# Graph attention layer followed by a quantised graph convolution

A Trainium2 kernel in raw Bass, and a series of changes to it. Each change is traced through the code, then its result is given.

The assertion `HT == 8` fixes N = 2048, so NT = 16, UG = 4, NG = 8 and RING = 8. The attention layer runs in units, each one pair of heads (`pair`) against one half of the nodes (`f`), and each unit has four groups of four key tiles per head. For every group and head the ScalarE writes the first `ACT_OF[f][g * HP + h]` mask tiles of slot `f * UG + g` and `own_masks` on the VectorE writes the rest; `adjacency` then ANDs the slot with the transposed adjacency, and the TensorE multiplies it with the staged values. The semaphores `masks_made` and `act_masks` count finished tiles per engine, `masks_ready` releases a group to the TensorE, and `mask_free` hands the slot back. Group 0 of unit 0 is made early from `early2`, inside the first phase, because this phase carves up `region` from `16384 // RING` on, past slot 0.

## The inputs

The reference program's inputs, by name, type and shape:

~~~text
x: float32 [2048, 512]
adj: float32 [2048, 2048]
L0_gnn_W_seq: float32 [512, 512]
L0_gnn_a1: float32 [32]
L0_gnn_a2: float32 [32]
L0_gnn_W_out: float32 [512, 512]
L0_gnn_b_out: float32 [512]
L1_gnn_adj_scaling_factor: float32 []
L1_gnn_weight: float32 [512, 512]
L1_gnn_wgt_alpha: float32 []
L1_gnn_act_alpha: float32 []
L1_gnn_act_alpha2: float32 []
~~~

## The kernel

This version passes the check below. Parts that the changes do not touch are left out, as marked.

~~~python
from contextlib import ExitStack
from types import SimpleNamespace
import concourse.bass as bass
from concourse import mybir
F32 = mybir.dt.float32
F16 = mybir.dt.float16
FP8 = mybir.dt.float8e4
U8 = mybir.dt.uint8
U32 = mybir.dt.uint32
ALU = mybir.AluOpType
ACT = mybir.ActivationFunctionType
AX_X = mybir.AxisListType.X
AX_XY = mybir.AxisListType.XY
RMAX = bass.bass_isa.ReduceOp.max
RADD = bass.bass_isa.ReduceOp.add
P = 128
SLOPE = 0.2
EPS = 1e-5
ACT_LEVELS = 15.0
WGT_LEVELS = 7.0
MAGIC = 1.5 * 2.0 ** 23
SHARP = 2.0 ** 100
ONE8 = 0x38
MONE8 = 0xB8
TWO8 = 0x40
H_SCALE = 2.0 ** 8
W_TOP = 2.0 ** 4
V_TOP = 2.0 ** 15
DEN_TOP = 2.0 ** 8
def gat_block_kernel(nc, x, adj, w_seq, a1, a2, w_out, b_out, adj_sf, w_l1, wgt_alpha, act_alpha, act_alpha2, out):
    N, D = x.shape
    DH = a1.shape[0]
    H = D // DH
    NT = N // P
    KC = D // P
    HP = 2
    NPAIR = H // HP
    NHALF = 2
    HN = N // NHALF
    HT = HN // P
    C = DH + 1
    HC = 2 * 2 * C
    WA = D + 2 * H
    JG = 4
    UG = NT // JG
    NG = HP * UG
    RING = NHALF * UG
    BODY = 2 * NHALF
    NU = NPAIR * NHALF
    HB = 4
    XG = 2
    XT = slice(XG * JG, XG * JG + JG)
    ACT_OF = [[2, 2, 3, 4, 0, 0, 4, 4], [3, 3, 3, 4, 0, 0, 4, 3]]
    ACT_PAIR = sum(sum(of) for of in ACT_OF)
    DVE_PAIR = NHALF * NG * JG - ACT_PAIR
    assert all(len(of) == NG and sum(of[HP * XG:HP * XG + HP]) == 0 for of in ACT_OF) and HT == 8 and N % (4 * P) == 0
    with ExitStack() as ctx:
        def sb(name, shape, dt):
            return ctx.enter_context(nc.sbuf_tensor(name, shape, dt))
        adjT = sb("adjT", [P, NT, N], U8)
        seqh = sb("seqh", [P, NT, H, DH], F32)
        region = sb("region", [P, 16384], F32)
        vparts = sb("vparts", [P, 2, NT, HP * HC], F16)
        s1row = sb("s1row", [P, NHALF, HP, HN], F32)
        wout16 = sb("wout16", [P, KC, 2, D], F16)
        wq = sb("wq", [P, KC, D], F16)
        vtmp = sb("vtmp", [P, 2, NT, HP, C], F32)
        sums = sb("sums", [P, 2, HT, HP, 2, C], F32)
        comb = sb("comb", [P, HT, HP, C], F32)
        rden = sb("rden", [P, HT, HP], F32)
        identf = sb("identf", [P, P], F32)
        identh = sb("identh", [P, P], F16)
        brow = sb("brow", [P, D], F32)
        s12 = sb("s12", [P, NT, 2 * H], F32)
        expab = sb("expab", [P, 2, NT, H], F32)
        denab = sb("denab", [P, 2, NT, H], F32)
        uvals = sb("uvals", [P, NT, H, 2], F32)
        tmpn = sb("tmpn", [P, NT, H], F32)
        tmps = sb("tmps", [P, NT, H], F32)
        negs2 = sb("negs2", [P, 2, HP, NT], F32)
        sharp2 = sb("sharp2", [P, 2, HP, NT], F32)
        early2 = sb("early2", [P, 2, HP, JG], F32)
        s1T = sb("s1T", [P, NT // 4, P], F32)
        maxes = sb("maxes", [P, H], F32)
        gmaxes = sb("gmaxes", [P, H], F32)
        deg = sb("deg", [P, NT], F32)
        empty = sb("empty", [P, NT], F32)
        fscale = sb("fscale", [P, NT], F32)
        par = sb("par", [P, 40], F32)
        lnst = sb("lnst", [P, 2, 6], F32)
        lnmv = sb("lnmv", [P, 2, 2], F32)
        lnve = sb("lnve", [P, 2], F32)
        lnrs = sb("lnrs", [P, 2], F32)
        lnrq = sb("lnrq", [P, 2], F32)
        lnnm = sb("lnnm", [P, 2], F32)
        def carver(start):
            at = [start]
            def carve(n):
                at[0] += n
                assert at[0] <= 16384
                return region[:, at[0] - n:at[0]]
            return carve
        masks8 = region[:].bitcast(U8).rearrange("p (s h t n) -> p s h t n", s=RING, h=HP, t=JG)
        masks = region[:].bitcast(FP8).rearrange("p (s h t n) -> p s h t n", s=RING, h=HP, t=JG)
        masksw = region[:].bitcast(U32).rearrange("p (s h t n) -> p s h t n", s=RING, h=HP, t=JG)
        adjTw = adjT[:].rearrange("p t n -> p (t n)").bitcast(U32).rearrange("p (t n) -> p t n", t=NT)
        adjT8 = adjT[:].rearrange("p t n -> p (t n)").bitcast(FP8).rearrange("p (t n) -> p t n", t=NT)
        diffw = wout16[:].rearrange("p c l n -> p (c l n)").bitcast(U32).rearrange("p (h t n) -> p h t n", h=HP, t=JG)
        diff = wout16[:].rearrange("p c l n -> p (c l n)").bitcast(FP8).rearrange("p (h t n) -> p h t n", h=HP, t=JG)
        carve = carver(16384 // RING)
        adjf = carve(2 * N).rearrange("p (b n) -> p b n", b=2)
        adjb = carve(N).bitcast(F16).rearrange("p (b n) -> p b n", b=2)
        xs = carve(2 * D).rearrange("p (b n) -> p b n", b=2)
        hf = carve(2 * D).rearrange("p (b n) -> p b n", b=2)
        h16 = carve(2 * D).bitcast(F16).rearrange("p (b l n) -> p b l n", b=2, l=2)
        wseq = carve(KC * WA).rearrange("p (c n) -> p c n", c=KC)
        wseq16 = carve(KC * WA).bitcast(F16).rearrange("p (c l n) -> p c l n", c=KC, l=2)
        hT = vtmp[:].rearrange("p a t h c -> p (a t h c)")[:, 0:HB * D].bitcast(F16).rearrange(
            "p (b l c n) -> p b l c n", b=HB, l=2, c=KC)
        vflat = vparts[:].rearrange("p a b c -> p (a b c)")
# ... lines 121 to 140 left out
        bank = [ctx.enter_context(nc.psum_tensor(f"bank{i}", [P, 512], F32)) for i in range(8)]
        bank16 = [b[:].bitcast(F16).rearrange("p (t n) -> p t n", t=8) for b in bank]
        def pc(name):
            i = PAR.index(name)
            return par[:, i:i + 1]
        PAR = """adj_sf wgt_alpha act_alpha act_alpha2 minus_half minus_one minus_magic one w1_sum w1_total w1_nmean
# ... lines 147 to 161 left out
        s = SimpleNamespace(**{n: ctx.enter_context(nc.semaphore(n)) for n in names})
        x_in = [ctx.enter_context(nc.semaphore(f"x_in{b}")) for b in range(2)]
        adj_in = [ctx.enter_context(nc.semaphore(f"adj_in{b}")) for b in range(2)]
        s1row_in = [ctx.enter_context(nc.semaphore(f"s1row_in{f}")) for f in range(NHALF)]
        out_done = [ctx.enter_context(nc.semaphore(f"out_done{b}")) for b in range(4)]
        s1_dram = nc.dram_tensor("s1_rows", (H, N), F32, kind="Internal").ap()
        def settled(eng):
            eng.sem_inc(s.gate)
        block = ctx.enter_context(nc.Block())
        A_STEPS = NT + 3
        SCORE_STEPS = [u + (4 if u < NT // 2 else 3 if u < NT - 2 else 2) for u in range(NT)]
        S1T_STEPS = [SCORE_STEPS[4 * c + 3] + 1 for c in range(NT // 4)]
        def score_tiles(step):
            return [u for u in range(NT) if SCORE_STEPS[u] == step]
        C_STEPS = NT + 8
        EARLY = {NT + 1: [(0, 8)], NT + 2: [(1, 9)], NT + 3: [(0, 10), (2, 8)], NT + 4: [(1, 11), (3, 8)],
                 NT + 5: [(2, 12), (0, 12)], NT + 6: [(3, 13), (1, 13)], NT + 7: [(0, 14), (2, 14)]}
        @block.sync
        def _(sp):
# ... lines 181 to 195 left out
            def store_s1(c):
                sp.wait_ge(s.s1T_copied, c + 1)
                for g in range(4):
                    t = 4 * c + g
                    sp.dma_start(s1_dram[:, t * P:(t + 1) * P], s1T[2 * H * g:2 * H * g + H, c, :]).then_inc(s.s1_stored, 16)
            def row_load(f, pair):
                src = s1_dram[bass.ds(pair * HP, HP), f * HN:(f + 1) * HN]
                sp.dma_start(s1row[:, f, :, :], src.partition_broadcast(P)).then_inc(s1row_in[f], 16)
            for f in range(NHALF):
                for c in (2 * f, 2 * f + 1):
                    store_s1(c)
                sp.wait_ge(s.s1_stored, 16 * 8 * (f + 1))
                row_load(f, 0)
            with sp.Fori(1, NPAIR) as pair:
                for f in range(NHALF):
                    sp.wait_ge(s.masks_ready, pair * (2 * NG) + (f - 1) * NG)
                    row_load(f, pair)
            sp.dma_start(brow[:], b_out.rearrange("(a n) -> a n", a=1).broadcast_to((P, D))).then_inc(s.brow_in, 16)
            sp.wait_ge(s.masks_ready, (NU - 1) * NG)
# ... lines 215 to 228 left out
        def _(pool):
# ... lines 230 to 251 left out
            def value_products():
                pool.wait_ge(s.wseq_scaled, 1)
                pool.wait_ge(s.arow_in, 32)
                wv = wseq[:, :, 0:D].rearrange("p c (h d) -> p c h d", h=H)
                for c in range(KC):
                    ins = pool.tensor_tensor(prods[1][:, c], wv[:, c], arow[:, 1:2, :].to_broadcast([P, H, DH]), ALU.mult)
                ins.then_inc(s.prod1, 1)
            links = [0]
            def link(ins):
                links[0] += 1
                ins.then_inc(s.param_chain, 1)
                pool.wait_ge(s.param_chain, links[0])
            def weight_scale():
                link(pool.tensor_scalar(pc("w1_var"), pc("w1_sstot"), 1.0 / (D * D - 1), None, ALU.mult))
                link(pool.tensor_tensor(pc("w1_rstd"), pc("w1_var"), pc("minus_half"), ALU.pow))
                link(pool.tensor_tensor(pc("r_wa"), pc("wgt_alpha"), pc("minus_one"), ALU.pow))
                pool.tensor_scalar(pc("w1_scale"), pc("w1_rstd"), pc("r_wa"), WGT_LEVELS, ALU.mult, ALU.mult
                                   ).then_inc(s.w1_scale_ready, 1)
            def layer2_scalars():
                pool.wait_ge(s.par_in, 64)
                link(pool.tensor_tensor(pc("r_aa"), pc("act_alpha"), pc("minus_one"), ALU.pow))
                link(pool.tensor_scalar(pc("quant_scale"), pc("r_aa"), ACT_LEVELS, None, ALU.mult))
                link(pool.tensor_tensor(pc("r_aa2"), pc("act_alpha2"), pc("minus_one"), ALU.pow))
                link(pool.tensor_scalar(pc("deltas"), pc("act_alpha"), pc("wgt_alpha"), 1.0 / WGT_LEVELS, ALU.mult, ALU.mult))
                link(pool.tensor_tensor(pc("sup_scale"), pc("deltas"), pc("r_aa2"), ALU.mult))
                link(pool.tensor_tensor(pc("r_sf"), pc("adj_sf"), pc("minus_one"), ALU.pow))
                link(pool.tensor_scalar(pc("sf_sf"), pc("r_sf"), pc("adj_sf"), -1.0 / ACT_LEVELS, ALU.mult, ALU.mult))
                pool.tensor_tensor(pc("out_scale"), pc("sf_sf"), pc("act_alpha2"), ALU.mult).then_inc(s.params_ready, 1)
# ... lines 280 to 298 left out
            VC = 3
            def stage_s2(pair, buf):
                heads = bass.ds(pair * HP, HP)
                pool.tensor_copy(negs2[:, buf].rearrange("p h t -> p t h"), tmpn[:, :, heads]).then_inc(s.s2_staged, 1)
                pool.tensor_copy(sharp2[:, buf].rearrange("p h t -> p t h"), tmps[:, :, heads]).then_inc(s.s2_staged, 1)
            def difference(unit, f):
                pool.wait_ge(s.masks_ready, unit * NG + HP * (XG + 1))
                if not isinstance(unit, int) or unit > 0:
                    pool.wait_ge(s.mask_free, unit * UG + (RING - UG + XG + 1))
                    settled(pool)
                for h in range(HP):
                    ins = pool.tensor_tensor(diffw[:, h], masksw[:, f * UG + XG, h],
                                             adjTw[:, XG * JG:(XG + 1) * JG, f * HN // 4:(f + 1) * HN // 4],
                                             ALU.add)
                ins.then_inc(s.diff_ready, 1)
            def stage_values(pair, buf, groups):
                heads = bass.ds(pair * HP, HP)
                if groups[0] == 0 and (not isinstance(pair, int) or pair > 0):
                    pool.wait_ge(s.staged, pair * UG)
                    settled(pool)
                parts = vparts[:, buf].rearrange("p t (h a l c) -> p a l t h c", h=HP, a=2, l=2)
# ... lines 320 to 322 left out
                for g in groups:
                    tiles = slice(g * JG, (g + 1) * JG)
                    for a in range(2):
                        factor = expab[:, a, tiles, heads].unsqueeze(3).to_broadcast([P, JG, HP, DH])
                        pool.tensor_tensor(vtmp[:, a, tiles, :, 0:DH], seqh[:, tiles, heads, :], factor, ALU.mult)
                        pool.tensor_tensor(parts[:, a, 0, tiles, :, 0:DH], seqh[:, tiles, heads, :], factor,
                                           ALU.mult).then_inc(s.value_chain, 1)
                    pool.wait_ge(s.value_chain, pair * (VC * UG) + (g * VC + 2))
                    settled(pool)
                    pool.tensor_tensor(parts[:, 0, 1, tiles], vtmp[:, 0, tiles], parts[:, 0, 0, tiles],
                                       ALU.subtract).then_inc(s.value_chain, 1)
                    pool.tensor_tensor(parts[:, 1, 1, tiles], vtmp[:, 1, tiles], parts[:, 1, 0, tiles],
                                       ALU.subtract).then_inc(s.staged, 1)
            def combine(unit, pair, f, stages=(0, 1, 2)):
                heads = bass.ds(pair * HP, HP)
                if 0 in stages:
                    pool.wait_ge(s.evac_done, unit * HT + 2 * HT)
# ... lines 340 to 363 left out
            with pool.Fori(0, NPAIR // 2 - 1) as body:
                for w in range(2):
                    pair = body * 2 + w
                    combine(pair * NHALF, pair, 0)
                    difference(pair * NHALF + 2, 0)
                    combine(pair * NHALF + 1, pair, 1)
                    stage_s2(pair + 2, w)
                    stage_values(pair + 2, w, range(UG // 2))
                    difference(pair * NHALF + 3, 1)
                    stage_values(pair + 2, w, range(UG // 2, UG))
            for unit in range(NU - BODY, NU - 1):
                combine(unit, unit // NHALF, unit % NHALF)
                if unit + 2 < NU:
                    difference(unit + 2, unit % NHALF)
            def hidden_low(t):
                pool.wait_ge(s.hid_high, t + 1)
                if t >= 2:
                    pool.wait_ge(s.hidp_ready, t - 1)
                pool.tensor_tensor(hid16[:, t % 2, 1], seqh[:, t].rearrange("p h d -> p (h d)"), hid16[:, t % 2, 0],
                                   ALU.subtract).then_inc(s.hid_low, 1)
# ... lines 384 to 407 left out
        def _(act):
            for t in range(A_STEPS):
# ... lines 410 to 429 left out
                if t == NT:
                    act.wait_ge(s1row_in[0], 16)
                    act.wait_ge(s.early_s2, 1)
                    for h in range(HP):
                        for jt in range(ACT_OF[0][h]):
                            act.activation(masks[:, 0, h, jt, :], s1row[:, 0, h, :], ACT.Sigmoid, bias=early2[:, 1, h, jt:jt + 1],
                                           scale=SHARP, saturate=False).then_inc(s.act_masks, 1)
# ... lines 437 to 445 left out
            def act_unit(unit, s1_count, s2_count, w, f, first=0):
                act.wait_ge(s1row_in[f], s1_count)
                act.wait_ge(s.s2_staged, s2_count)
                for g in range(first, UG):
                    if g == XG:
                        continue
                    act.wait_ge(s.mask_free, unit * UG + (g + 1))
                    settled(act)
                    for h in range(HP):
                        for jt in range(ACT_OF[f][g * HP + h]):
                            act.activation(masks[:, f * UG + g, h, jt, :], s1row[:, f, h, :], ACT.Sigmoid,
                                           bias=sharp2[:, w, h, g * JG + jt:g * JG + jt + 1], scale=SHARP,
# ... lines 458 to 465 left out
            def hidden_high(t):
                act.wait_ge(s.r_free, NU if t < HT else NU + 1)
                if t >= 2:
                    act.wait_ge(s.hidp_ready, t - 1)
                    act.wait_ge(s.hid_low, t - 1)
                act.activation(hid16[:, t % 2, 0], seqh[:, t].rearrange("p h d -> p (h d)"), ACT.Copy).then_inc(s.hid_high, 1)
            act.wait_ge(s.zback_ready, 1)
            act.wait_ge(s.mask_free, RING + (NU - 1) * UG + XG + 1)
            act.activation(wout16[:, :, 0, :], wout, ACT.Copy, scale=pc("wo_scale")).then_inc(s.wo_high, 1)
            act.wait_ge(s.w1_in, 16)
# ... lines 476 to 484 left out
            for t in range(C_STEPS):
# ... lines 486 to 507 left out
                if 0 <= u < NT:
                    act.wait_ge(s.us_up, u + 1)
                    if u // JG == XG:
                        act.activation(supq[:, u, :], us[:, u % 2, :], ACT.Identity, bias=pc("half_magic"),
                                       scale=-0.5).then_inc(s.sup_ready, 1)
# ... lines 513 to 522 left out
        def _(dve):
            links = [0]
            def link(ins):
                links[0] += 1
                ins.then_inc(s.ws_chain, 1)
                dve.wait_ge(s.ws_chain, links[0])
            def scale_weights():
                dve.wait_ge(s.wseq_in, 16)
                dve.tensor_reduce(pc("ws_part"), wseq[:, :, 0:D], AX_XY, ALU.max, apply_absolute_value=True
                                  ).then_inc(s.ws_part_ready, 1)
                dve.wait_ge(s.ws_max_ready, 1)
                link(dve.tensor_scalar(pc("ws_c"), pc("ws_max"), 1e-30, None, ALU.max))
                link(dve.reciprocal(pc("ws_r"), pc("ws_c")))
                dve.tensor_scalar(pc("ws_back"), pc("ws_c"), 1.0 / (W_TOP * H_SCALE), None, ALU.mult)
                dve.tensor_scalar(wseq[:, :, 0:D], wseq[:, :, 0:D], pc("ws_r"), W_TOP, ALU.mult, ALU.mult
                                  ).then_inc(s.wseq_scaled, 1)
            def weights_low():
                dve.wait_ge(s.wseq_high, 1)
                dve.tensor_tensor(wseq16[:, :, 1, 0:D], wseq[:, :, 0:D], wseq16[:, :, 0, 0:D], ALU.subtract
                                  ).then_inc(s.wseq_split, 1)
            def times_a1():
                dve.wait_ge(s.arow_in, 32)
                dve.wait_ge(s.wseq_scaled, 1)
                wv = wseq[:, :, 0:D].rearrange("p c (h d) -> p c h d", h=H)
                for c in range(KC):
                    ins = dve.tensor_tensor(prods[0][:, c], wv[:, c], arow[:, 0:1, :].to_broadcast([P, H, DH]), ALU.mult)
                ins.then_inc(s.prod0, 1)
            def score_columns(a):
                dve.wait_ge((s.prod0, s.prod1)[a], 1)
                for c in range(KC):
                    ins = dve.tensor_reduce(wseq[:, c, D + a * H:D + (a + 1) * H], prods[a][:, c], AX_X, ALU.add)
                ins.then_inc(s.wa_summed, 1)
            def split_score_columns():
                dve.wait_ge(s.wa_summed, 2)
                dve.tensor_copy(wseq16[:, :, 0, D:WA], wseq[:, :, D:WA]).then_inc(s.wa_high, 1)
                dve.wait_ge(s.wa_high, 1)
                dve.tensor_tensor(wseq16[:, :, 1, D:WA], wseq[:, :, D:WA], wseq16[:, :, 0, D:WA], ALU.subtract
                                  ).then_inc(s.wa_ready, 1)
            def quantise_weights():
                dve.wait_ge(s.w1_scale_ready, 1)
                dve.tensor_scalar(w1raw, w1raw, pc("w1_nmean"), pc("w1_scale"), ALU.add, ALU.mult).then_inc(s.w1_chain, 1)
                dve.wait_ge(s.w1_chain, 1)
                dve.tensor_scalar(w1raw, w1raw, -WGT_LEVELS, WGT_LEVELS, ALU.max, ALU.min).then_inc(s.w1_chain, 1)
                dve.wait_ge(s.w1_chain, 2)
                dve.tensor_scalar(wqflat, w1raw, MAGIC, -MAGIC, ALU.add, ALU.add).then_inc(s.wq_ready, 1)
            def statistics(t):
                b = t % 2
                dve.wait_ge(x_in[b], 16 * (t // 2 + 1))
                dve.bn_stats(lnst[:, b, :], xs[:, b, :]).then_inc(s.bn_done, 1)
                dve.wait_ge(s.bn_done, t + 1)
                if t >= 2:
                    dve.wait_ge(s.nm_ready, t - 1)
                dve.bn_aggr(lnmv[:, b, :], lnst[:, b, :]).then_inc(s.stats_ready, 1)
            def own_masks(unit, w, f, g, h, early=False):
                for jt in range(ACT_OF[f][g * HP + h], JG):
                    dve.tensor_scalar(masks8[:, f * UG + g, h, jt, :], s1row[:, f, h, :],
                                      early2[:, 0, h, jt:jt + 1] if early else negs2[:, w, h, g * JG + jt:g * JG + jt + 1],
                                      float(TWO8 if g == XG else ONE8), ALU.is_ge, ALU.mult).then_inc(s.masks_made, 1)
            for t in range(A_STEPS):
                b = t % 2
                if t == 0:
                    statistics(0)
                if t + 1 < NT:
                    statistics(t + 1)
                if t == 0:
                    scale_weights()
                if t == 1:
                    times_a1()
                    weights_low()
                u = t - 3
                if 0 <= u < NT:
                    dve.wait_ge(s.seqp_ready, u + 1)
                    dve.tensor_scalar(seqh[:, u].rearrange("p h d -> p (h d)"), bank[2 + u % 2][:], pc("ws_back"), None,
                                      ALU.mult).then_inc(s.seq_done, 1)
                for u in score_tiles(t - 1):
                    dve.wait_ge(s.scorep_ready, u + 1)
                    dve.tensor_scalar(s12[:, u, :], bank[4 + 3 * (u % 2)][:, 0:2 * H], pc("ws_back"), None,
                                      ALU.mult).then_inc(s.score_done, 1)
                if t == NT - 2:
                    s2e = s12[:, 0:JG, H:H + HP].rearrange("p t h -> p h t")
                    dve.tensor_scalar(early2[:, 0], s2e, -1.0, None, ALU.mult)
                    dve.tensor_scalar(early2[:, 1], s2e, SHARP, None, ALU.mult).then_inc(s.early_s2, 1)
                if t < NT:
                    dve.wait_ge(s.adj_cast, t + 1)
                    dve.tensor_scalar(empty[:, t:t + 1], deg[:, t:t + 1], 0.5, None, ALU.is_lt).then_inc(s.empty_done, 1)
                    dve.wait_ge(s.empty_done, t + 1)
                    dve.tensor_scalar(adjb[:, b, :], adjb[:, b, :], empty[:, t:t + 1], None, ALU.add).then_inc(s.adj_fixed, 1)
                u = t - 1
                if 0 <= u < NT:
                    dve.wait_ge(s.hTp_ready, u + 1)
                    if u >= HB:
                        dve.wait_ge(s.scorep_ready, u - HB + 1)
                    dve.tensor_copy(hT[:, u % HB].rearrange("p l c n -> p (l c) n"), bank16[u % 2]).then_inc(s.hT_ready, 1)
                    dve.wait_ge(s.adjp_hi, u + 1)
                    columns = slice(u * P, (u + 1) * P)
                    dve.tensor_scalar(adjT[:, XT, columns], bank16[6][:, 0:JG], float(TWO8), None, ALU.mult)
                    dve.tensor_scalar(adjT[:, 12:16, columns], bank16[6][:, JG:8], float(MONE8), None, ALU.mult
                                      ).then_inc(s.adjT_hi, 1)
                if t == NT + 1:
                    dve.wait_ge(s1row_in[0], 16)
                    for h in range(HP):
                        own_masks(0, 0, 0, 0, h, early=True)
                if t == 2:
                    score_columns(0)
                if t == 3:
                    score_columns(1)
                    split_score_columns()
            dve.sem_inc(s.evac_done, HT)
            s1 = s12[:, :, 0:H]
            s2 = s12[:, :, H:2 * H]
            dve.wait_ge(s.score_done, NT)
            dve.tensor_reduce(maxes[:], s2.rearrange("p t h -> p h t"), AX_X, ALU.max).then_inc(s.maxes_ready, 1)
            dve.tensor_scalar(tmpn[:], s2, -1.0, None, ALU.mult).then_inc(s.negs2_ready, 1)
            dve.tensor_scalar(tmps[:], s2, SHARP, None, ALU.mult).then_inc(s.negs2_ready, 1)
            dve.tensor_scalar(pc("v_bound"), pc("ws_c"), float(D), 1.0, ALU.mult, ALU.max).then_inc(s.prep_chain, 1)
            dve.wait_ge(s.gmax_ready, 1)
            s2max = gmaxes[:].unsqueeze(1).to_broadcast([P, NT, H])
            dve.tensor_tensor(expab[:, 0], s2, s2max, ALU.subtract).then_inc(s.prep_chain, 1)
            dve.tensor_tensor(tvals, s1, s2max, ALU.add).then_inc(s.prep_chain, 1)
            dve.wait_ge(s.prep_chain, 3)
            dve.tensor_scalar(expab[:, 1], expab[:, 0], SLOPE, None, ALU.mult).then_inc(s.prep_dve, 1)
            dve.tensor_scalar(uvals[:, :, :, 0], tvals, 0.0, 1.0 - SLOPE, ALU.min, ALU.mult)
            dve.tensor_scalar(uvals[:, :, :, 1], tvals, 0.0, SLOPE - 1.0, ALU.max, ALU.mult).then_inc(s.prep_dve, 1)
            dve.reciprocal(pc("v_r"), pc("v_bound")).then_inc(s.prep_chain, 1)
            dve.wait_ge(s.prep_exp, 1)
            dve.wait_ge(s.prep_chain, 4)
            dve.tensor_scalar(denab[:], expab[:], DEN_TOP, None, ALU.mult).then_inc(s.vals_ready, 1)
            dve.wait_ge(s.vals_ready, 1)
            dve.tensor_scalar(expab[:], expab[:], pc("v_r"), V_TOP, ALU.mult, ALU.mult).then_inc(s.prep_chain, 1)
            dve.wait_ge(s.prep_chain, 5)
            for ab in (expab, denab):
                dve.tensor_scalar(ab[:, 0, XT], ab[:, 0, XT], 0.5, None, ALU.mult)
                ins = dve.tensor_scalar(ab[:, 1, XT], ab[:, 1, XT], -0.5, None, ALU.mult)
            ins.then_inc(s.vals_ready, 1)
            def split_wout():
                dve.wait_ge(s.wout_in, 16)
                dve.tensor_reduce(pc("wo_part"), wout, AX_XY, ALU.max, apply_absolute_value=True).then_inc(s.wo_part_ready, 1)
                dve.wait_ge(s.wo_max_ready, 1)
                link(dve.tensor_scalar(pc("wo_c"), pc("wo_max"), 1e-30, None, ALU.max))
                link(dve.reciprocal(pc("wo_r"), pc("wo_c")))
                dve.tensor_scalar(pc("z_back"), pc("wo_c"), pc("v_bound"), DEN_TOP / (V_TOP * W_TOP), ALU.mult, ALU.mult)
                dve.tensor_scalar(pc("wo_scale"), pc("wo_r"), W_TOP, None, ALU.mult).then_inc(s.zback_ready, 1)
            def split_wout_low():
                dve.wait_ge(s.wo_high, 1)
                dve.scalar_tensor_tensor(wout16[:, :, 1, :], wout, pc("wo_scale"), wout16[:, :, 0, :], ALU.mult, ALU.subtract
                                         ).then_inc(s.wo_ready, 1)
            def layer2_scales():
                dve.wait_ge(s.params_ready, 1)
                link(dve.tensor_scalar(fscale[:], empty[:], -1.0, 1.0, ALU.mult, ALU.add))
                dve.tensor_scalar(fscale[:], fscale[:], pc("out_scale"), None, ALU.mult)
                dve.wait_ge(s.brow_in, 16)
                dve.tensor_scalar(brow[:], brow[:], -1.0, None, ALU.add)
            def adjacency(pair, f, g, h):
                n = g * HP + h
                acts = f * sum(ACT_OF[0]) + sum(ACT_OF[f][:n + 1])
                dve.wait_ge(s.masks_made, pair * DVE_PAIR + (f * NG + n + 1) * JG - acts)
                dve.wait_ge(s.act_masks, pair * ACT_PAIR + acts)
                dve.tensor_tensor(masksw[:, f * UG + g, h], masksw[:, f * UG + g, h],
                                  adjTw[:, g * JG:(g + 1) * JG, f * HN // 4:(f + 1) * HN // 4],
                                  ALU.bitwise_and).then_inc(s.masks_ready, 1)
            def evacuate(unit, f, it):
                if it < HT - 1:
                    dve.wait_ge(s.bank_full, unit * (HT - 1) + (it + 1))
                else:
                    dve.wait_ge(s.mask_free, unit * UG + (UG + RING))
                dve.tensor_reduce(sums[:, f, it].rearrange("p h a c -> p (h a) c"),
                                  bank[it][:, 0:HP * HC].rearrange("p (k l c) -> p k c l", k=HP * 2, l=2),
                                  AX_X, ALU.add).then_inc(s.evac_done, 1)
            def reciprocals(unit):
                dve.wait_ge(s.comb_add, unit + 1)
                dve.reciprocal(rden[:], comb[:, :, :, DH]).then_inc(s.rden_done, 1)
            def unit_masks(unit, pair, w, f, evac, recip):
                dve.wait_ge(s1row_in[f], pair * 16 + 16)
                dve.wait_ge(s.s2_staged, pair * 2 + 2)
                for g in range(UG):
                    its = iter(range(HT)) if g == evac else iter(())
                    def two_evacuations():
                        for it in (next(its, None), next(its, None)):
                            if it is not None:
                                evacuate(unit - 1, 1 - f, it)
                    dve.wait_ge(s.mask_free, unit * UG + (g + 1))
                    own_masks(unit, w, f, g, 0)
                    if g == evac and (not isinstance(unit, int) or unit > 1):
                        dve.wait_ge(s.r_free, unit - 1)
                    two_evacuations()
                    if recip and f == 0 and g == XG:
                        reciprocals(unit - 2)
                    own_masks(unit, w, f, g, 1)
                    two_evacuations()
                    adjacency(pair, f, g, 0)
                    two_evacuations()
                    adjacency(pair, f, g, 1)
                    two_evacuations()
                    if recip and f == 1 and g == 0:
                        reciprocals(unit - 2)
            adjacency(0, 0, 0, 0)
            adjacency(0, 0, 0, 1)
            dve.wait_ge(s.s2_staged, 2)
            dve.wait_ge(s.mask_free, UG)
            for h in range(HP):
                own_masks(0, 0, 0, 1, h)
                own_masks(0, 0, 0, XG, h)
            for g, h in ((1, 0), (1, 1), (2, 0), (2, 1)):
                adjacency(0, 0, g, h)
            for h in range(HP):
                own_masks(0, 0, 0, 3, h)
            for h in range(HP):
                adjacency(0, 0, 3, h)
            dve.wait_ge(s.prep_exp, 2)
            dve.tensor_scalar(uvals[:, :, :, 1], uvals[:, :, :, 1], -1.0, None, ALU.mult).then_inc(s.u_ready, 1)
            unit_masks(1, 0, 0, 1, UG - 2, False)
            unit_masks(2, 1, 1, 0, UG - 1, True)
            unit_masks(3, 1, 1, 1, UG - 1, True)
            with dve.Fori(1, NPAIR // 2) as body:
                for j in range(BODY):
                    unit_masks(body * BODY + j, body * 2 + j // NHALF, j // NHALF, j % NHALF, UG - 1, True)
            reciprocals(NU - 2)
            split_wout()
            layer2_scales()
            dve.wait_ge(s.r_free, NU)
            for it in range(HT):
                if it == HT // 2:
                    split_wout_low()
                evacuate(NU - 1, 1, it)
            for t in range(C_STEPS):
                if t == 4:
                    quantise_weights()
                if t == 5:
                    reciprocals(NU - 1)
                u = t - 3
                if 0 <= u < NT:
                    dve.wait_ge(s.e_ready, u + 1)
                    dve.wait_ge(s.r_ready, u + 1)
                    dve.scalar_tensor_tensor(x1[:, u, :], es[:, u % 2, :], 1.0, x1[:, u, :], ALU.min, ALU.add).then_inc(s.x1_ready, 1)
                    dve.wait_ge(s.x1_ready, u + 1)
                    dve.bn_stats(lnst[:, u % 2, :], x1[:, u, :]).then_inc(s.cbn_done, 1)
                    dve.wait_ge(s.cbn_done, u + 1)
                    if u >= 2:
                        dve.wait_ge(s.cnm, u - 1)
                    dve.bn_aggr(lnmv[:, u % 2, :], lnst[:, u % 2, :]).then_inc(s.cstats_ready, 1)
                u = t - 2
                if 0 <= u < NT:
                    dve.wait_ge(s.zsum_ready, u + 1)
                    if u >= 2:
                        dve.wait_ge(s.e_ready, u - 1)
                    dve.scalar_tensor_tensor(zs[:, u % 2, :], bank[2 + u % 2][:], pc("z_back"), brow[:], ALU.mult, ALU.add
                                             ).then_inc(s.z_ready, 1)
                    dve.wait_ge(s.z_ready, u + 1)
                    dve.wait_ge(s.x1_loaded, 64)
                    dve.scalar_tensor_tensor(x1[:, u, :], zs[:, u % 2, :], -1.0, x1[:, u, :], ALU.max, ALU.add).then_inc(s.r_ready, 1)
                u = t - 4
                if 0 <= u < NT:
                    dve.wait_ge(s.h2_ready, u + 1)
                    if u >= 2:
                        dve.wait_ge(s.qTp_ready, u - 1)
                    dve.tensor_scalar(qb[:, u % 2, :], h2[:, u % 2, :], MAGIC, -MAGIC, ALU.add, ALU.add).then_inc(s.qb_ready, 1)
                u = t - 5
                if 0 <= u < NT:
                    dve.wait_ge(s.qTp_ready, u + 1)
                    if u >= 2:
                        dve.wait_ge(s.supp_ready, u - 1)
                    dve.tensor_scalar(qT[:, u % 2], bank16[4 + u % 2][:, 0:KC, :], ACT_LEVELS, None, ALU.min).then_inc(s.qT_ready, 1)
                u = t - 7
                if 0 <= u < NT:
                    dve.wait_ge(s.us_ready, u + 1)
                    dve.tensor_scalar(us[:, u % 2, :], us[:, u % 2, :], ACT_LEVELS, MAGIC, ALU.min, ALU.add).then_inc(s.us_up, 1)
            for t in range(NT):
                dve.wait_ge(s.fin_full, t + 1)
                if t >= 4:
# ... lines 792 to 795 left out
        def _(pe):
            THREE = ((0, 0), (0, 1), (1, 0))
            def copies_s1T(step):
                return sum(st <= step for st in S1T_STEPS)
# ... lines 800 to 854 left out
            with pe.Fori(0, NPAIR // 2) as body:
                for j in range(BODY):
# ... lines 857 to 859 left out
                    for g in range(UG):
                        pe.wait_ge(s.masks_ready, unit * NG + HP * (g + 1))
                        pe.wait_ge(s.staged, body * (2 * UG) + (w * UG + g + 1))
                        if g == XG:
                            pe.wait_ge(s.diff_ready, unit + 1)
                        for it in range(HT):
# ... lines 866 to 871 left out
                            for jt in range(JG):
                                key = g * JG + jt
                                if g == XG:
                                    for h in range(HP):
                                        for a, m in enumerate((masks[:, f * UG + g, h, jt, tile], diff[:, h, jt, tile])):
                                            ins = pe.matmul(out_b[:, h, a, :], m, parts_b[:, key, h, a, :],
                                                            start=False, stop=False, skip_group_check=True)
                                    continue
                                for h in range(HP):
                                    pe.matmul(bank[it][:, h * HC:(h + 1) * HC],
                                              masks[:, f * UG + g, h, jt, it * P:(it + 1) * P],
                                              vparts[:, w, key, h * HC:(h + 1) * HC],
                                              start=key == 0 and h == 0, stop=False, skip_group_check=True)
                                ins = pe.matmul(out_b[:, :, 1, :], adjT8[:, key, f * HN + it * P:f * HN + (it + 1) * P],
                                                parts_b[:, key, :, 1, :], start=False, stop=key == NT - 1,
                                                skip_group_check=True)
                            if g == UG - 1 and it < HT - 1:
                                ins.then_inc(s.bank_full, 1)
                        ins.then_inc(s.mask_free, 1)
            added = [0] * NT
            def aggregate(t, upto):
                pe.wait_ge(s.sup_ready, upto)
                for jt in range(added[t], upto):
                    ins = pe.matmul(bank[t % 8][:], adjT8[:, jt, t * P:(t + 1) * P], supq[:, jt, :],
                                    start=jt == 0, stop=jt == NT - 1)
                if upto == NT:
                    ins.then_inc(s.fin_full, 1)
                added[t] = upto
# ... lines 900 to 956 left out
_INS = ["x", "adj", "L0_gnn_W_seq", "L0_gnn_a1", "L0_gnn_a2", "L0_gnn_W_out", "L0_gnn_b_out",
        "L1_gnn_adj_scaling_factor", "L1_gnn_weight", "L1_gnn_wgt_alpha", "L1_gnn_act_alpha", "L1_gnn_act_alpha2"]
def kernel(**inputs):
# ... lines 960 to 964 left out
    for name in _INS:
# ... lines 966 to 969 left out
        args.append(nc.dram_tensor(f"in_{name}", a.shape, mybir.dt.from_np(a.dtype), kind="ExternalInput").ap())
    n, d = inputs["x"].shape
    args.append(nc.dram_tensor("out_x", (n, d), F32, kind="ExternalOutput").ap())
# ... lines 973 to 976 left out
~~~

## The check

Each version is built for the chip and then run in the instruction-level simulator with its race detector on. The run must end, and the outputs must be finite and agree with the reference within bounds. A version can fail by a data race (a PSUM bank conflict among them), a semaphore race, a deadlock, NaN or inf, wrong values, a read of memory that it has not written, or a refusal by the build. The simulator fills memory that was never written with NaN and refuses most reads of bytes that still belong to an earlier tile.

## Change 1, to the kernel above

~~~diff
--- before.py
+++ after.py
@@ -50,7 +50,7 @@
     HB = 4
     XG = 2
     XT = slice(XG * JG, XG * JG + JG)
-    ACT_OF = [[2, 2, 3, 4, 0, 0, 4, 4], [3, 3, 3, 4, 0, 0, 4, 3]]
+    ACT_OF = [[2, 2, 3, 4, 0, 0, 4, 4], [3, 3, 4, 4, 0, 0, 3, 3]]
     ACT_PAIR = sum(sum(of) for of in ACT_OF)
     DVE_PAIR = NHALF * NG * JG - ACT_PAIR
     assert all(len(of) == NG and sum(of[HP * XG:HP * XG + HP]) == 0 for of in ACT_OF) and HT == 8 and N % (4 * P) == 0
~~~

In `ACT_OF[1]` one tile of group 1, head 0 moves from `own_masks` to the ScalarE, and one tile of group 3, head 0 moves the other way. Two things are to be checked: whether the `masks_made` and `act_masks` thresholds in `adjacency` cover exactly the tiles it reads for `f` = 1, and whether `act_unit` writes a slot of `masks` only after `mask_free` has released it.

`ACT_OF[1]` still sums to 20, so `own_masks` makes 1, 1, 0, 0, 4, 4, 1, 1 tiles in unit 1, in the group and head order of `unit_masks`. Unit 0 leaves `masks_made` at 13. For pair 0 and `f` = 1 the expression `(f * NG + n + 1) * JG - acts` gives 14, 15, 15, 15, 19, 23, 24, 25, the running sums of those tiles. The `act_masks` thresholds are 22, 25, 29, 33, 33, 33, 36, 39, the running sums of `range(ACT_OF[f][g * HP + h])` on top of 19. The Trainium skill (PSUM — Partial Sum Buffer) states that both queues are strict FIFO, so a count stands for a prefix of tiles. The thresholds cover exactly what is read.

`act_unit` writes slot `f * UG + g` after `act.wait_ge(s.mask_free, unit * UG + (g + 1))`. From unit 2 on, the slot's previous user is unit - 2. By the count in `evacuate`, `unit * UG + (UG + RING)` for a whole unit, that user's group g is release 8 + 4(unit - 2) + g + 1 = 4 unit + g + 1. This equals the awaited value and contains no entry of `ACT_OF`, so each slot is released before it is written; units 0 and 1 wait on the first `RING` releases, which the change leaves as they were.

Verdict: it passes the check.

Result: the version passed the check.

## Change 2, to the kernel above

~~~diff
--- before.py
+++ after.py
@@ -50,7 +50,7 @@
     HB = 4
     XG = 2
     XT = slice(XG * JG, XG * JG + JG)
-    ACT_OF = [[2, 2, 3, 4, 0, 0, 4, 4], [3, 3, 3, 4, 0, 0, 4, 3]]
+    ACT_OF = [[2, 2, 4, 4, 0, 0, 4, 3], [3, 3, 3, 4, 0, 0, 4, 3]]
     ACT_PAIR = sum(sum(of) for of in ACT_OF)
     DVE_PAIR = NHALF * NG * JG - ACT_PAIR
     assert all(len(of) == NG and sum(of[HP * XG:HP * XG + HP]) == 0 for of in ACT_OF) and HT == 8 and N % (4 * P) == 0
~~~

In `ACT_OF[0]` the ScalarE takes one more tile of group 1, head 0 and one fewer of group 3, head 1. Two things are to be checked: whether `ACT_PAIR` and `DVE_PAIR` still match the tiles each engine makes per pair, and whether the `masks_made` counts that `adjacency` awaits in unit 0 cover its tiles in the order in which `own_masks` makes them.

Row 0 of `ACT_OF` sums to 19 and row 1 to 20, so `ACT_PAIR` is 39 and `DVE_PAIR` is 2 * 8 * 4 - 39 = 25. `own_masks` loops over `range(ACT_OF[f][g * HP + h], JG)`, which gives 2, 2, 0, 0, 4, 4, 0, 1 = 13 tiles for `f` = 0 and 1, 1, 1, 0, 4, 4, 0, 1 = 12 for `f` = 1. The sum is 25, so every later pair's offset matches.

In unit 0 the calls run group 0 early, then group 1 head 0, `XG` head 0, group 1 head 1, `XG` head 1, then group 3. Group 1 contributes no DVE tile for either head, so `masks_made` reads 4 after group 0, 8 after `XG` head 0, 12 after `XG` head 1 and 13 after group 3.

The thresholds in `adjacency` are 2, 4, 4, 4, 8, 12, 12, 13. The two group 1 calls need only group 0's count, since their tiles are all the ScalarE's and are awaited through `act_masks` at 8 and 12. The call that crosses the group order makes zero tiles, so each count covers the tiles read.

Verdict: it passes the check.

Result: the version passed the check.

## Change 3, on top of change 2

~~~diff
--- before.py
+++ after.py
@@ -50,7 +50,7 @@
     HB = 4
     XG = 2
     XT = slice(XG * JG, XG * JG + JG)
-    ACT_OF = [[2, 2, 4, 4, 0, 0, 4, 3], [3, 3, 3, 4, 0, 0, 4, 3]]
+    ACT_OF = [[3, 3, 3, 3, 0, 0, 4, 3], [3, 3, 3, 4, 0, 0, 4, 3]]
     ACT_PAIR = sum(sum(of) for of in ACT_OF)
     DVE_PAIR = NHALF * NG * JG - ACT_PAIR
     assert all(len(of) == NG and sum(of[HP * XG:HP * XG + HP]) == 0 for of in ACT_OF) and HT == 8 and N % (4 * P) == 0
~~~

The first four entries of `ACT_OF[0]` become 3 each, so that both heads of group 1 leave one tile to `own_masks`. Two things are to be checked: whether `masks_made` at the threshold of `adjacency(0, 0, 1, 1)` implies that head 1's group 1 tile is written, and whether the tiles written early through `early2` and the ScalarE's tiles together fill group 0.

`own_masks` now makes 1, 1, 1, 1, 4, 4, 0, 1 tiles in unit 0. The loop calls `own_masks(0, 0, 0, 1, h)` and `own_masks(0, 0, 0, XG, h)` inside `for h in range(HP)`. So `masks_made` goes to 2 with group 0, 3 with group 1 head 0, 4 to 7 with `XG` head 0, and only then to 8 with group 1 head 1.

`adjacency(0, 0, 1, 1)` has n = 3 and acts = 12, so it waits for 16 - 12 = 4. The first `XG` head 0 tile already supplies that count. The call reads all of `masksw[:, 1, 1]`, whose tile jt = 3 is increment 8, so no wait orders that write before the read, and the read races with it. The Trainium skill (VectorE: DVE Perf Modes) reports that one intervening DVE op removes the stale read, and five stand between here, so by that measurement the missing order breaks the checker's rule and not the chip's bytes.

Group 0 is complete: the ScalarE's `range(ACT_OF[0][h])` writes jt 0 to 2 and `own_masks` writes jt 3 for each head. That does not help the group 1 read.

Verdict: it fails with a data race.

Result: the version failed with a data race.

~~~text
RaceCondition: Single-core race (core 0)
READ(region) without proper synchronization with prior op WRITE(region) which is DVE instruction #192, but this READ is only synchronized with DVE instructions through #188.
Prior Instruction I-2314 : DVE TensorScalarPtr out=[dt.uint8@region_set+15360:[[65536, 128], [1, 1024]]] in=[dt.float32@s1row_set+1024:[[4096, 128], [1, 1024]], dt.float32@negs2_set+23:[[64, 128], [1, 1]], 56] op0=AluOpType.is_ge reverse0=False op1=AluOpType.mult reverse1=False apply_transpose=False is_tensor_scalar_addr=False is_scalar_tensor_tensor=False is_tensor_tensor_scan=False negate_second_output=False  update:S[masks_made]++1
[cut]
~~~

## Change 4, to the kernel above

~~~diff
--- before.py
+++ after.py
@@ -50,7 +50,7 @@
     HB = 4
     XG = 2
     XT = slice(XG * JG, XG * JG + JG)
-    ACT_OF = [[2, 2, 3, 4, 0, 0, 4, 4], [3, 3, 3, 4, 0, 0, 4, 3]]
+    ACT_OF = [[2, 3, 3, 4, 0, 0, 4, 3], [3, 3, 3, 4, 0, 0, 4, 3]]
     ACT_PAIR = sum(sum(of) for of in ACT_OF)
     DVE_PAIR = NHALF * NG * JG - ACT_PAIR
     assert all(len(of) == NG and sum(of[HP * XG:HP * XG + HP]) == 0 for of in ACT_OF) and HT == 8 and N % (4 * P) == 0
@@ -719,9 +719,9 @@
             adjacency(0, 0, 0, 1)
             dve.wait_ge(s.s2_staged, 2)
             dve.wait_ge(s.mask_free, UG)
-            for h in range(HP):
-                own_masks(0, 0, 0, 1, h)
-                own_masks(0, 0, 0, XG, h)
+            for g in (1, XG):
+                for h in range(HP):
+                    own_masks(0, 0, 0, g, h)
             for g, h in ((1, 0), (1, 1), (2, 0), (2, 1)):
                 adjacency(0, 0, g, h)
             for h in range(HP):
~~~

One tile of `ACT_OF[0]` moves from group 3, head 1 to group 0, head 1, and unit 0's `own_masks` calls now finish group 1 before starting `XG`. Two things are to be checked: whether the ScalarE and `own_masks` split group 0 without gap or overlap in the `early2` path, and whether the order of `masks_made` increments matches the cumulative counts in `adjacency`.

In the early path the ScalarE loops `for jt in range(ACT_OF[0][h])` and writes jt 0 and 1 of head 0 and jt 0 to 2 of head 1, after `act.wait_ge(s.early_s2, 1)`. `own_masks(0, 0, 0, 0, h, early=True)` loops over `range(ACT_OF[f][g * HP + h], JG)` with g = 0, so it writes jt 2 and 3 of head 0 and jt 3 of head 1. Both index the same entry, so group 0's eight tiles are each written once.

The DVE tiles of unit 0 are now 2, 1, 1, 0, 4, 4, 0, 1. With `for g in (1, XG):` outermost, both heads of group 1 come before both heads of `XG`, and group 3 follows. `masks_made` therefore stands at 2, 3, 4, 4, 8, 12, 12, 13 after each group and head.

The expression `(f * NG + n + 1) * JG - acts` has acts of 2, 5, 8, 12, 12, 12, 16, 19 and gives 2, 3, 4, 4, 8, 12, 12, 13. Every threshold is the count reached when that head's `own_masks` call is done, so program order and the cumulative count agree.

Verdict: it passes the check.

Result: the version passed the check.

## Change 5, on top of change 4

~~~diff
--- before.py
+++ after.py
@@ -50,7 +50,7 @@
     HB = 4
     XG = 2
     XT = slice(XG * JG, XG * JG + JG)
-    ACT_OF = [[2, 3, 3, 4, 0, 0, 4, 3], [3, 3, 3, 4, 0, 0, 4, 3]]
+    ACT_OF = [[3, 3, 3, 3, 0, 0, 4, 3], [3, 3, 3, 4, 0, 0, 4, 3]]
     ACT_PAIR = sum(sum(of) for of in ACT_OF)
     DVE_PAIR = NHALF * NG * JG - ACT_PAIR
     assert all(len(of) == NG and sum(of[HP * XG:HP * XG + HP]) == 0 for of in ACT_OF) and HT == 8 and N % (4 * P) == 0
~~~

`ACT_OF[0]` gives the ScalarE one more tile of group 0, head 0 and one fewer of group 1, head 1. Two things are to be checked: whether `masks_made` at the threshold of `adjacency(0, 0, 1, 1)` covers the tile that `own_masks` now writes there, and whether `act_masks` reaches each `adjacency` threshold only once the ScalarE's tiles for it are written.

The DVE tiles of unit 0 are 1, 1, 1, 1, 4, 4, 0, 1. The version it starts from calls `own_masks` in `for g in (1, XG):` with the heads inside, so after group 0's two increments come group 1 head 0 as the third and group 1 head 1 as the fourth, and only then the eight `XG` tiles. `adjacency(0, 0, 1, 1)` has acts = 12 and waits for 16 - 12 = 4. The fourth increment is the jt = 3 tile of `masks8[:, 1, 1]` that this call reads, so the tile is covered. The remaining thresholds are 8, 12, 12, 13, which are again the running sums.

The ScalarE's early loop runs head 0 and then head 1, three tiles each, so `act_masks` reaches 3 and 6 for group 0. `act_unit` walks g, h and jt upwards and skips `XG`, whose entries are 0, with 3, 3, 4, 3 tiles for groups 1 and 3. The running sums are 9, 12, 16 and 19. `adjacency` awaits 3, 6, 9, 12, 12, 12, 16, 19, so each wait ends only when that head's ScalarE tiles are counted.

Verdict: it passes the check.

Result: the version passed the check.

## Change 6, on top of change 4

~~~diff
--- before.py
+++ after.py
@@ -709,19 +709,22 @@
                         reciprocals(unit - 2)
                     own_masks(unit, w, f, g, 1)
                     two_evacuations()
-                    adjacency(pair, f, g, 0)
+                    adjacency(unit, f, g, 0)
                     two_evacuations()
-                    adjacency(pair, f, g, 1)
+                    adjacency(unit, f, g, 1)
                     two_evacuations()
                     if recip and f == 1 and g == 0:
                         reciprocals(unit - 2)
-            adjacency(0, 0, 0, 0)
-            adjacency(0, 0, 0, 1)
+            dve.wait_ge(s1row_in[0], 16)
             dve.wait_ge(s.s2_staged, 2)
             dve.wait_ge(s.mask_free, UG)
-            for g in (1, XG):
+            for g in (0, 1):
                 for h in range(HP):
                     own_masks(0, 0, 0, g, h)
+            adjacency(0, 0, 0, 0)
+            own_masks(0, 0, 0, XG, 0)
+            adjacency(0, 0, 0, 1)
+            own_masks(0, 0, 0, XG, 1)
             for g, h in ((1, 0), (1, 1), (2, 0), (2, 1)):
                 adjacency(0, 0, g, h)
             for h in range(HP):
~~~

`unit_masks` now passes `unit` instead of `pair` to `adjacency`, and unit 0 makes group 0 again from `negs2` and interleaves `XG` masks with `adjacency` calls. Two things are to be checked: whether unit 0's `masks_made` increments agree with the thresholds of `adjacency`, and whether the `masks_made` and `act_masks` counts that `adjacency` awaits in `unit_masks` can be reached at that point.

The calls at `t == NT + 1` are still there and make 2 and 1 tiles of group 0, so `masks_made` is 3 when unit 0 begins. The new loop `for g in (0, 1):` writes group 0 again: head 0's jt 2 and 3 are increments 4 and 5, head 1's jt 3 is 6, and group 1 head 0 is 7. `adjacency(0, 0, 0, 0)` then waits for 4 - 2 = 2, which the early increments met long before.

It reads `masksw[:, 0, 0]`, whose jt 2 and 3 were just rewritten, and nothing awaits increments 4 and 5. The read races with the rewrite. Two other `own_masks` writes lie between, and one DVE op in between removed the stale read that the Trainium skill measures (VectorE: DVE Perf Modes), so on the chip this read alone would likely get the right bytes.

`unit_masks(1, 0, 0, 1, UG - 2, False)` holds a second fault. `adjacency(unit, ...)` waits there for 25 + 36 - 22 = 39, while `own_masks`, the only source of `masks_made`, has made 16 in unit 0 and 2 in unit 1. DVE would wait for itself. Unit 0 comes earlier on the queue, so the race is met first.

Verdict: it fails with a data race.

Result: the version failed with a data race.

~~~text
RaceCondition: Single-core race (core 0)
READ(region) without proper synchronization with prior op WRITE(region) which is DVE instruction #186, but this READ is only synchronized with DVE instructions through #181.
Prior Instruction I-2305 : DVE TensorScalarPtr wait:S[mask_free]>=4 out=[dt.uint8@region_set+2048:[[65536, 128], [1, 1024]]] in=[dt.float32@s1row_set:[[4096, 128], [1, 1024]], dt.float32@negs2_set+2:[[64, 128], [1, 1]], 56] op0=AluOpType.is_ge reverse0=False op1=AluOpType.mult reverse1=False apply_transpose=False is_tensor_scalar_addr=False is_scalar_tensor_tensor=False is_tensor_tensor_scan=False negate_second_output=False  update:S[masks_made]++1
[cut]
~~~

## Change 7, on top of change 5

~~~diff
--- before.py
+++ after.py
@@ -50,7 +50,7 @@
     HB = 4
     XG = 2
     XT = slice(XG * JG, XG * JG + JG)
-    ACT_OF = [[3, 3, 3, 3, 0, 0, 4, 3], [3, 3, 3, 4, 0, 0, 4, 3]]
+    ACT_OF = [[3, 3, 3, 3, 0, 0, 3, 4], [3, 3, 4, 3, 0, 0, 4, 3]]
     ACT_PAIR = sum(sum(of) for of in ACT_OF)
     DVE_PAIR = NHALF * NG * JG - ACT_PAIR
     assert all(len(of) == NG and sum(of[HP * XG:HP * XG + HP]) == 0 for of in ACT_OF) and HT == 8 and N % (4 * P) == 0
@@ -709,19 +709,22 @@
                         reciprocals(unit - 2)
                     own_masks(unit, w, f, g, 1)
                     two_evacuations()
-                    adjacency(pair, f, g, 0)
+                    adjacency(unit, f, g, 0)
                     two_evacuations()
-                    adjacency(pair, f, g, 1)
+                    adjacency(unit, f, g, 1)
                     two_evacuations()
                     if recip and f == 1 and g == 0:
                         reciprocals(unit - 2)
-            adjacency(0, 0, 0, 0)
-            adjacency(0, 0, 0, 1)
+            dve.wait_ge(s1row_in[0], 16)
             dve.wait_ge(s.s2_staged, 2)
             dve.wait_ge(s.mask_free, UG)
-            for g in (1, XG):
+            for g in (0, 1):
                 for h in range(HP):
                     own_masks(0, 0, 0, g, h)
+            adjacency(0, 0, 0, 0)
+            own_masks(0, 0, 0, XG, 0)
+            adjacency(0, 0, 0, 1)
+            own_masks(0, 0, 0, XG, 1)
             for g, h in ((1, 0), (1, 1), (2, 0), (2, 1)):
                 adjacency(0, 0, g, h)
             for h in range(HP):
~~~

Both rows of `ACT_OF` are redistributed, `unit_masks` passes `unit` to `adjacency`, and unit 0 makes group 0 from `negs2` and interleaves `XG` masks with `adjacency`. Two things are to be checked: whether every `masks_made` and `act_masks` threshold in `adjacency` is reachable when `unit_masks` awaits it, and whether the `masks_made` count in unit 0 includes each group 0 tile exactly once.

`unit_masks` begins with unit 1, `f` = 1, and `adjacency(unit, f, g, 0)` puts 1 in place of pair 0. With `DVE_PAIR` = 25 and acts = 19 + 3 it waits for `masks_made` at 25 + 36 - 22 = 39. `own_masks` is the only source, and by then it has made 2 early tiles, 13 in unit 0 and 2 of group 0 in unit 1, which is 17. DVE would stop on a count that only its own later instructions can raise, so that threshold is unreachable.

This is met second, since unit 0 runs before it. The early calls at `t == NT + 1` remain and make jt 3 of each head, so `masks_made` is 2. The loop `for g in (0, 1):` then writes the same two tiles from `negs2` as increments 3 and 4, so each DVE tile of group 0 is counted twice.

`adjacency(0, 0, 0, 0)` waits for 4 - 3 = 1, already met by the first early tile, and reads `masksw[:, 0, 0]` including jt 3, which increment 3 has just rewritten. No wait covers that increment, so the read races with the write. Three other DVE writes lie between, so the chip's bytes would likely survive this read alone.

Verdict: it fails with a data race.

Result: the version failed with a data race.

~~~text
RaceCondition: Single-core race (core 0)
READ(region) without proper synchronization with prior op WRITE(region) which is DVE instruction #185, but this READ is only synchronized with DVE instructions through #180.
Prior Instruction I-2304 : DVE TensorScalarPtr wait:S[mask_free]>=4 out=[dt.uint8@region_set+3072:[[65536, 128], [1, 1024]]] in=[dt.float32@s1row_set:[[4096, 128], [1, 1024]], dt.float32@negs2_set+3:[[64, 128], [1, 1]], 56] op0=AluOpType.is_ge reverse0=False op1=AluOpType.mult reverse1=False apply_transpose=False is_tensor_scalar_addr=False is_scalar_tensor_tensor=False is_tensor_tensor_scan=False negate_second_output=False  update:S[masks_made]++1
[cut]
~~~
